# A change to a kernel

A Trainium2 kernel in raw Bass. Each change is traced through the code before it is run; then its result is given, and at the end why.

## The inputs

From the reference program:

~~~python
kernel_name = 'mk_xattn_seq_d1_seqx_r8_ae25a0'
~~~

The reference program's inputs, by name, type and shape:

~~~text
x: float32 [64, 64, 128]
ctx_768: float32 [64, 64, 96]
L0_xattn_Wq1: float32 [128, 1024]
L0_xattn_Wk1: float32 [128, 1024]
L0_xattn_Wv1: float32 [128, 1024]
L0_xattn_Wo1: float32 [1024, 128]
L0_xattn_bo1: float32 [128]
L0_xattn_Wq2: float32 [128, 1024]
L0_xattn_Wk2: float32 [96, 1024]
L0_xattn_Wv2: float32 [96, 1024]
L0_xattn_Wo2: float32 [1024, 128]
L0_xattn_bo2: float32 [128]
L0_xattn_Wp: float32 [128, 1024]
L0_xattn_bp: float32 [1024]
L0_xattn_Wf: float32 [512, 128]
L0_xattn_bf: float32 [128]
L0_xattn_g1: float32 [128]
L0_xattn_b1: float32 [128]
L0_xattn_g2: float32 [128]
L0_xattn_b2: float32 [128]
L0_xattn_g3: float32 [128]
L0_xattn_b3: float32 [128]
~~~

## The kernel

This version passes the check below. Parts that the changes do not touch are left out, as marked.

~~~python
import concourse.bass as bass
from concourse import mybir
from concourse.alu_op_type import AluOpType as ALU
from contextlib import ExitStack
def xattn_block(nc, x, ctx_in, Wq1, Wk1, Wv1, Wo1, bo1, Wq2, Wk2, Wv2, Wo2, bo2, Wp, bp, Wf, bf,
                g1, b1, g2, b2, g3, b3, out):
    f32 = mybir.dt.float32
    f32r = mybir.dt.float32r
    ACT = mybir.ActivationFunctionType
    AX = mybir.AxisListType
    B, N, D = x.shape
    DC = ctx_in.shape[2]
    INNER = Wq1.shape[1]
    DH = 64
    H = INNER // DH
    HP = H // 2
    FF = Wf.shape[0]
    GB = 4
    PP = GB // 2
    GT = GB * N
    NG = B // GB
    NPAIR = B // 2
    SCALE = DH ** -0.5
    EPS = 1e-5
    HALF = H // 2 * N
    TF = H * GT // 512
    NCH = FF // 128
    PARTS = ((0, 0), (1, 0), (0, 1))
    DK = (D, DC)
    A2, FFK = NG, 2 * NG
    KEND = 3 * NG
    stack = ExitStack()
    with stack:
        def sb(name, shape, dt=f32):
            return stack.enter_context(nc.sbuf_tensor(name, shape, dt))
        def sem(name):
            return stack.enter_context(nc.semaphore(name))
        xs = sb("xs", [128, NPAIR, D])
        ident = sb("ident", [128, 128])
        AW = [[sb(f"AW{a}{s}", [128, H, D], f32r) for s in "hl"] for a in range(2)]
        OW = [[sb(f"OW{a}{s}", [128, H, D], f32r) for s in "hl"] for a in range(2)]
        wp_raw = sb("wp_raw", [128, 2 * FF])
        wf_raw = sb("wf_raw", [128, NCH, D])
        gam = sb("gam", [128, 3, D])
        bet = sb("bet", [128, 3, D])
        bo_col = sb("bo_col", [128, 3])
        bp_col = sb("bp_col", [128, 2 * NCH])
        xt = [[sb(f"xt{k}{s}", [128, PP, 4 * 64], f32r) for s in "hl"] for k in range(2)]
        kd = [[sb(f"kd{k}{s}", [128, GB, 128], f32r) for s in "hl"] for k in range(2)]
        kn = sb("kn", [128, PP, D])
        cx = [sb(f"cx{k}", [128, GB, DC]) for k in range(2)]
        ct = [sb(f"ct{s}", [128, GT], f32r) for s in "hl"]
        P = [sb(f"P{p}", [128, H * N]) for p in range(PP)]
        pt = sb("pt", [128, HP, 2, 128], f32r)
        xz = sb("xz", [128, PP, D])
        xg = sb("xg", [128, PP, D])
        xn = sb("xn", [128, PP, D])
        oT = sb("oT", [128, GT])
        stats = sb("stats", [128, PP, 6])
# ... lines 60 to 66 left out
        nmx = sb("nmx", [128, H])
        sm = sb("sm", [128, PP, H])
        rs = sb("rs", [128, PP, H])
        with ExitStack() as region:
            def rb(name, shape, dt=f32):
                return region.enter_context(nc.sbuf_tensor(name, shape, dt))
            wst, wT, wo_st = [], [], []
            for a in range(2):
                wst.append([rb(f"wst{a}{w}", [128, INNER]) for w in "kqv"])
                wT.append([rb(f"wT{a}{w}", [128, HP, 128]) for w in "kq"])
                if a == 1:
                    wo_st.append(rb("wo_st1", [128, HP, D]))
                    wT[1].append(rb("wT1v", [128, HP, 128]))
                else:
                    wo_st.append(P[0][:, :].rearrange("p (h d) -> p h d", h=HP))
                    wT[0].append(P[1][:, :].rearrange("p (h d) -> p h d", h=HP))
                    rb("spare", [128, 2 * GB * H * N - 5 * INNER])
        with ExitStack() as region:
            T = [rb(f"T{s}", [128, GB, H, N], f32r) for s in "hl"]
            U = [rb(f"U{s}", [128, H, GT], f32r) for s in "hl"]
        with ExitStack() as region:
            wp = [rb(f"wp{s}", [128, 2 * FF], f32r) for s in "hl"]
            wf = [rb(f"wf{s}", [128, NCH, D], f32r) for s in "hl"]
            gel = rb("gel", [128, NCH, GT])
            yf = [rb(f"yf{k}", [128, NCH, GT]) for k in range(2)]
            yh = [[rb(f"y{k}{s}", [128, NCH, GT], f32r) for s in "hl"] for k in range(2)]
        ps_s = [stack.enter_context(nc.psum_tensor(f"ps_s{i}", [128, 512], f32)) for i in range(2)]
        ring = [stack.enter_context(nc.psum_tensor(f"ring{i}", [128, 512], f32)) for i in range(5)]
        ps_m = stack.enter_context(nc.psum_tensor("ps_m", [128, 512], f32))
# ... lines 96 to 118 left out
        xt_lo = sem("xt_lo")
        ct_hi = sem("ct_hi")
        ct_lo = sem("ct_lo")
# ... lines 122 to 133 left out
        pt_fill = sem("pt_fill")
# ... lines 135 to 138 left out
        u_lo = sem("u_lo")
        o_fill = sem("o_fill")
# ... lines 141 to 153 left out
        def batches(t):
            return t[:, :, :].rearrange("d p (q c) -> d p q c", c=64)[:, :, 0:4:3, :]
        def pairs(K):
            return xs[:, bass.ds(PP * K, PP), :]
        def phase(K, a):
            return K // NG if isinstance(K, int) else a
        def steps(eng, step, before_last=None):
            step(0, 0, None)
            with eng.Fori(0, 6) as i:
                for c in range(2):
                    step(2 * i + (c + 1), (c + 1) % 2, 0)
            for J in range(13, 17):
                step(J, J % 2, None)
            with eng.Fori(0, 6) as i:
                for c in range(2):
                    step(2 * i + (c + 17), (c + 1) % 2, 1)
            step(29, 1, None)
            step(30, 0, None)
            if before_last:
                before_last()
            step(31, 1, None)
        def known(J):
            return J if isinstance(J, int) else NG // 2
        def prep_plan(a):
            first = (0, 1, 8, 9)
            return ([("T", 4 * q, wT[a][w]) for w in range(3) for q in range(2)]
                    + [("A", n, AW[a]) for n in first] + [("O", n, OW[a]) for n in first])
        def DKW(a, i):
            return (DK[a], D, DK[a])[i // 2]
        def first_t_bank(K, i):
            return (10 + i if K == 0 else 36 + i) % 5
        def prep_bank(m):
            return ring[(m if m < 10 else 8 + m) % 5]
        def u_bank(p, c):
            return ring[((2 if p == 0 else 16) + c) % 5]
        def u_src(p, c, a):
            return u_bank(p, c)[0:DK[a], :].rearrange("d (h n) -> d h n", n=N)
        def u_dst(s, p, c, a):
            t = 128 * p + 64 * (c // 2)
            return U[s][0:DK[a], c % 2:H:2, t:t + N]
        block = stack.enter_context(nc.Block())
        @block.sync
        def _(sp):
            xv = x.rearrange("(t b) n d -> (b n) t d", b=2)
            ov = out.rearrange("(t b) n d -> (b n) t d", b=2)
            def load_w(a, w, src):
                if w == 3:
                    sp.dma_start(wo_st[a][:, :, :], src.rearrange("(h p) d -> p h d", p=128)).then_inc(w_in[a][w], 16)
                else:
                    sp.dma_start(wst[a][w][0:src.shape[0], :], src).then_inc(w_in[a][w], 16)
            def load_x(g):
                sp.dma_start(xs[:, PP * g:PP * g + PP, :], xv[:, PP * g:PP * g + PP, :]).then_inc(x_in[g], 16)
            def load_norm(n, g, b, done):
                sp.dma_start(gam[:, n, :], g.partition_broadcast(128)).then_inc(done, 16)
                sp.dma_start(bet[:, n, :], b.partition_broadcast(128)).then_inc(done, 16)
# ... lines 209 to 228 left out
            sp.dma_start(wf_raw[:, :, :], Wf.rearrange("(c p) d -> p c d", p=128)).then_inc(ff_in, 16)
            def load_context(k, buf, first):
                if not first:
                    sp.wait_ge(kd_ready, 8 * (k + A2 - 1))
                    sp.wait_ge(xt_fill, k + A2 - 1)
                src = ctx_in[bass.ds(GB * k, GB), :, :].rearrange("b s d -> s b d")
                for r in (0, 64):
                    sp.dma_start(cx[buf][r:r + 64, :, :], src).then_inc(cx_in[buf], 16)
            load_context(0, 0, True)
            load_context(1, 1, True)
# ... lines 239 to 241 left out
            def store(f):
                sp.wait_ge(fin_add, f + FFK + 1)
                sp.dma_start(ov[:, bass.ds(PP * f, PP), :], xs[:, bass.ds(PP * f, PP), :]).then_inc(out_st, 16)
# ... lines 245 to 248 left out
        def _(pool):
            pool.memset(ident[:, :], 0.0).then_inc(id_done, 1)
            pool.wait_ge(id_done, 1)
            pool.affine_select(out=ident[:, :], in_=ident[:, :], compare_op=ALU.not_equal, fill=1.0,
# ... lines 253 to 260 left out
            def inverse_std(K):
                pool.wait_ge(ln_var, 2 * K + 2)
                pool.tensor_tensor(veps[:, :], mv[:, :, 1], epsc[:, :], ALU.add).then_inc(eps_done, 1)
                pool.wait_ge(eps_done, K + 1)
                pool.tensor_tensor(rstd[:, :], veps[:, :], neghalf[:, :], ALU.pow).then_inc(ln_rstd, 1)
            def gain_offset(K, ln, first=False):
                pool.wait_ge(ln_z, 2 * K + 2)
                gb = gam[:, ln:ln + 1, :].broadcast_to([128, PP, D])
                bb = bet[:, ln:ln + 1, :].broadcast_to([128, PP, D])
                pool.tensor_tensor(xg[:, :, :], xz[:, :, :], gb, ALU.mult).then_inc(xg_done, 1)
                pool.wait_ge(xg_done, K + 1)
                if not first:
                    pool.wait_ge(xt_fill, K)
                pool.tensor_tensor(xn[:, :, :], xg[:, :, :], bb, ALU.add).then_inc(xn_ready, 1)
                if ln == 0:
                    key_hi(K, ln)
            def key_hi(K, ln):
                pool.tensor_tensor(kn[:, :, :].bitcast(f32r), xg[:, :, :],
                                   bet[:, ln:ln + 1, :].broadcast_to([128, PP, D]), ALU.add).then_inc(kn_hi, 1)
            def key_copies(K, buf, a, first=False):
                if not first and known(K) > 1:
                    pool.wait_ge(u_fill, 8 * K - 8)
                if a == 0:
                    pool.wait_ge(kn_hi, K + 1)
                    pool.wait_ge(xn_ready, K + 1)
                    hi, lo = [t[:, :, :].rearrange("r (p b) d -> r p b d", b=2) for t in kd[buf]]
                    n = 0
                    for b in range(2):
                        rows = slice(64 * b, 64 * b + 64)
                        off = bet[rows, 0:1, :].broadcast_to([64, PP, D])
                        for r in (0, 64):
                            pool.tensor_tensor(hi[r:r + 64, :, b, :], xg[rows, :, :], off, ALU.add)\
                                .then_inc(kd_ready, 1)
                            pool.wait_ge(kd_ready, 8 * K + (n + 1))
                            pool.tensor_tensor(lo[r:r + 64, :, b, :], xn[rows, :, :], kn[rows, :, :],
                                               ALU.subtract).then_inc(kd_ready, 1)
                            pool.wait_ge(kd_ready, 8 * K + (n + 2))
                            n += 2
                else:
                    k = K - A2
                    pool.wait_ge(cx_in[buf], 16 * (k - buf) + 32)
                    pool.tensor_tensor(kd[buf][0][:, :, 0:DC], cx[buf][:, :, :],
                                       one[:, :].unsqueeze(2).broadcast_to([128, GB, DC]), ALU.mult).then_inc(kd_hi, 1)
                    pool.wait_ge(kd_hi, k + 1)
                    pool.tensor_tensor(kd[buf][1][:, :, 0:DC], cx[buf][:, :, :],
                                       kd[buf][0][:, :, 0:DC].bitcast(f32), ALU.subtract).then_inc(kd_ready, 8)
            def normalise(K, p):
                pool.wait_ge(rs_done, 2 * K + p + 1)
                v = P[p][:, :].rearrange("r (h s) -> r h s", h=H)
                pool.tensor_tensor(v, v, rs[:, p, :].unsqueeze(2).broadcast_to([128, H, N]), ALU.mult).then_inc(p_norm, 1)
            def step(J, par, a):
                if known(J) < 31:
                    key_copies(J + 1, 1 - par, phase(J + 1, a))
                gain_offset(J + 2, phase(J + 2, a))
                if known(J) > 0:
                    normalise(J, 1)
                if known(J) < 31:
                    normalise(J + 1, 0)
                inverse_std(J + 3)
            inverse_std(0)
            pool.wait_ge(g_in, 32)
            gain_offset(0, 0, True)
# ... lines 323 to 326 left out
            pool.wait_ge(c_in, 128)
            normalise(0, 0)
            normalise(0, 1)
            def ff_weights():
                pool.wait_ge(ffw_hi, 2)
                pool.tensor_tensor(wp[1][:, :], wp_raw[:, :], wp[0][:, :].bitcast(f32),
                                   ALU.subtract).then_inc(ffw_lo, 1)
                pool.tensor_tensor(wf[1][:, :, :], wf_raw[:, :, :], wf[0][:, :, :].bitcast(f32),
                                   ALU.subtract).then_inc(ffw_lo, 1)
# ... lines 336 to 338 left out
            def y_rest(f, par):
                pool.wait_ge(y_hi, 2 * f + 2)
                h = slice(NCH // 2, NCH)
                pool.tensor_tensor(yh[par][1][:, h, :], yf[par][:, h, :], yh[par][0][:, h, :].bitcast(f32),
                                   ALU.subtract).then_inc(y_lo_2, 1)
# ... lines 344 to 359 left out
        def _(act):
            def prepare(a, banks):
                plan = prep_plan(a)
                for i in banks:
                    kind, n, dst = plan[i]
                    m = 14 * a + i
                    bank = prep_bank(m)
                    act.wait_ge(prep_fill, m + 1)
                    if kind == "T":
                        act.activation(dst[:, n:n + 2, 0:DKW(a, i)],
                                       bank[:, 0:2 * DKW(a, i)].rearrange("p (h d) -> p h d", h=2),
                                       ACT.Copy).then_inc(prep_a, 1)
                    else:
                        act.activation(dst[0][0:DK[a], n:n + 7:2, :],
                                       bank[0:DK[a], :].rearrange("p (h d) -> p h d", h=4),
                                       ACT.Copy).then_inc(prep_a, 1)
            def xt_half(K, par, a, first=False):
                act.wait_ge(xt_fill, K + 1)
                if not first:
                    act.wait_ge(s_fill, 4 * K - 4)
                act.activation(batches(xt[par][0]), ps_m[:, 0:GT].rearrange("d (p q c) -> d p q c", q=2, c=64),
                               ACT.Copy).then_inc(xt_hi, 1)
                if a == 1:
                    act.wait_ge(t_fill, 8 * K)
                    act.activation(ct[0][0:DC, :], ps_m[0:DC, GT:2 * GT], ACT.Copy).then_inc(ct_hi, 1)
            def t_half(K, a, first=False, banks=range(TF)):
                for i in banks:
                    act.wait_ge(t_fill, 8 * K + (i + 1))
                    if not first and i == 0:
                        act.wait_ge(s_fill, 4 * K)
                    bank = first_t_bank(K, i) if first == 1 or first == 2 else (8 + i) % 5
                    act.activation(T[0][:, :, 2 * i:2 * i + 2, :].rearrange("d b h s -> d h b s"),
                                   ring[bank][:, :].rearrange("d (h b s) -> d h b s", h=2, b=GB),
                                   ACT.Copy).then_inc(t_hi, 1)
            def exps_0(K, first=False):
                for h in range(H):
                    if h % HP == 0:
                        act.wait_ge(nmx_done, 2 * K + (h // HP + 1))
                    if h == 0 and not first:
                        act.wait_ge(pt_fill, 4 * K - 2)
                        act.wait_ge(rs_done, 2 * K - 1)
                    act.activation(P[0][:, N * h:N * h + N], ps_s[h // HP][:, N * (h % HP):N * (h % HP) + N],
                                   ACT.Exp, bias=nmx[:, h:h + 1], scale=SCALE,
                                   accum_out=sm[:, 0, h:h + 1]).then_inc(exp_0, 1)
            def exps_1(K, halves=(0, 1)):
                for h in halves:
                    act.wait_ge(s_sub, 2 * K + (h + 1))
                    v = P[1][:, HALF * h:HALF * h + HALF]
                    act.activation(v, v, ACT.Exp, scale=SCALE).then_inc(exp_1, 1)
            def pt_half(K, p, first=False):
                for q in range(2):
                    act.wait_ge(pt_fill, 4 * K + (2 * p + q + 1))
                    if q == 0 and not (first and p == 0):
                        act.wait_ge(u_fill, 8 * K + 4 * p)
                    src = ring[(6 * p + q) % 5][:, :].rearrange("r (h c) -> r h c", h=4)
                    for e, r in ((0, 0), (1, 64)):
                        act.activation(pt[r:r + 64, 4 * q:4 * q + 4, e, :], src[r:r + 64, :, :],
                                       ACT.Copy).then_inc(pt_hi, 1)
            def u_half(K, p, a, first=False):
                for c in range(4):
                    act.wait_ge(u_fill, 8 * K + (4 * p + c + 1))
                    if c == 0 and p == 0 and not first:
                        act.wait_ge(o_fill, K)
                    act.activation(u_dst(0, p, c, a), u_src(p, c, a), ACT.Copy).then_inc(u_hi, 1)
            def out_copy(K, a, src):
                act.wait_ge(o_fill, K + 1)
                if not (isinstance(K, int) and K == 0):
                    act.wait_ge(fin_fill, K)
                act.activation(oT[:, :], src, ACT.Identity, bias=bo_col[:, a:a + 1]).then_inc(o_out, 1)
            def step(J, par, a):
                pt_half(J, 0, known(J) == 0)
                if known(J) < 31:
                    exps_0(J + 1)
                if known(J) > 0:
                    out_copy(J - 1, phase(J - 1, a), ps_m[:, 0:GT])
                u_half(J, 0, phase(J, a), known(J) == 0)
                pt_half(J, 1)
                xt_half(J + 2, par, phase(J + 2, a))
                if known(J) < 31:
                    exps_1(J + 1, (0,))
                if known(J) < 30:
                    t_half(J + 2, phase(J + 2, a), banks=range(2))
                if known(J) < 31:
                    exps_1(J + 1, (1,))
                if known(J) < 30:
                    t_half(J + 2, phase(J + 2, a), banks=range(2, TF))
                u_half(J, 1, phase(J, a))
            prepare(0, range(10))
            act.wait_ge(consts, 7)
            xt_half(0, 0, 0, True)
            t_half(0, 0, 1)
            xt_half(1, 1, 0, True)
            prepare(0, range(10, 14))
            act.wait_ge(c_in, 128)
            exps_0(0, True)
            prepare(1, range(6))
            exps_1(0)
            prepare(1, range(6, 14))
            t_half(1, 0, 2)
            def ff_weights():
                act.wait_ge(ff_in, 32)
                act.wait_ge(s_fill, 4 * FFK)
                act.activation(wp[0][:, :], wp_raw[:, :], ACT.Copy).then_inc(ffw_hi, 1)
                act.activation(wf[0][:, :, :], wf_raw[:, :, :], ACT.Copy).then_inc(ffw_hi, 1)
            steps(act, step, ff_weights)
            def ff_xt(K, par):
                act.wait_ge(xt_fill, K + 1)
                act.activation(batches(xt[par][0]), ring[2][:, 0:GT].rearrange("d (p q c) -> d p q c", q=2, c=64),
                               ACT.Copy).then_inc(xt_hi, 1)
            def gelus(f, first=False):
                for c in range(NCH):
                    act.wait_ge(gate_fill, 2 * f + (c // 2 + 1))
                    if not first:
                        act.wait_ge(y_done, 4 * f - (3 - c))
                    act.activation(gel[:, c, :], ps_s[c // 2][:, GT * (c % 2):GT * (c % 2) + GT], ACT.Gelu,
                                   bias=bp_col[:, NCH + c:NCH + c + 1]).then_inc(gel_done, 1)
            def y_half(f, par):
                for i in range(2):
                    act.wait_ge(y_done, 4 * f + (2 * i + 2))
                    if i == 0:
                        act.wait_ge(o_fill, f + (FFK - 1))
                    h = slice(2 * i, 2 * i + 2)
                    act.activation(yh[par][0][:, h, :], yf[par][:, h, :], ACT.Copy).then_inc(y_hi, 1)
# ... lines 483 to 502 left out
        def _(dve):
            def prepare(a, banks):
                plan = prep_plan(a)
                for i in banks:
                    kind, n, dst = plan[i]
                    m = 14 * a + i
                    bank = prep_bank(m)
                    dve.wait_ge(prep_a, m + 1)
                    if kind == "T":
                        w = DKW(a, i)
                        dve.tensor_copy(dst[:, n + 2:n + 4, 0:w],
                                        bank[:, 2 * w:4 * w].rearrange("p (h d) -> p h d", h=2))\
                            .then_inc(prep_v, 1)
                    else:
                        dve.tensor_tensor(dst[1][0:DK[a], n:n + 7:2, :],
                                          bank[0:DK[a], :].rearrange("p (h d) -> p h d", h=4),
                                          dst[0][0:DK[a], n:n + 7:2, :].bitcast(f32), ALU.subtract)\
                            .then_inc(prep_v, 1)
            def xrow(K, a, p):
                return xs[:, bass.ds(PP * (K - a * NG) + p, 1), :].rearrange("r o d -> r (o d)")
            def norm_stats(K, a, first=False):
                if a > 0:
                    dve.wait_ge(fin_add, K - (NG - 1))
                for p in range(PP):
                    dve.bn_stats(stats[:, p, :], xrow(K, a, p)).then_inc(st_done, 1)
            def norm_aggregate(K):
                for p in range(PP):
                    dve.bn_aggr(mv[:, p, :], stats[:, p, :]).then_inc(ln_var, 1)
            def norm_apply(K, a, first=False):
                dve.wait_ge(ln_rstd, K + 1)
                if not first:
                    dve.wait_ge(xg_done, K)
                for p in range(PP):
                    dve.tensor_scalar(xz[:, p, :], xrow(K, a, p), mv[:, p, 0:1], rstd[:, p:p + 1],
                                      ALU.subtract, ALU.mult).then_inc(ln_z, 1)
            def xt_rest(K, par, a, src):
                dve.wait_ge(xt_hi, K + 1)
                if a == 1:
                    dve.wait_ge(ct_hi, K - (A2 - 1))
                dve.tensor_tensor(batches(xt[par][1]), src[:, 0:GT].rearrange("d (p q c) -> d p q c", q=2, c=64),
                                  batches(xt[par][0]).bitcast(f32),
                                  ALU.subtract).then_inc(xt_lo, 1)
                if a == 1:
                    dve.tensor_tensor(ct[1][0:DC, :], ps_m[0:DC, GT:2 * GT], ct[0][0:DC, :].bitcast(f32),
                                      ALU.subtract).then_inc(ct_lo, 1)
            def t_rest(K, first=0):
                for i in range(TF):
                    dve.wait_ge(t_hi, 8 * K + (i + 1))
                    bank = first_t_bank(K, i) if first else (8 + i) % 5
                    dst = [t[:, :, 2 * i:2 * i + 2, :].rearrange("d b h s -> d h b s") for t in T]
                    dve.tensor_tensor(dst[1], ring[bank][:, :].rearrange("d (h b s) -> d h b s", h=2, b=GB),
                                      dst[0].bitcast(f32), ALU.subtract).then_inc(t_lo, 1)
            def maxes_0(K, first=False):
                for h in range(2):
                    dve.wait_ge(s_fill, 4 * K + (h + 1))
                    m = mx[:, 0, HP * h:HP * h + HP]
                    dve.tensor_reduce(m, ps_s[h][:, :].rearrange("r (h s) -> r h s", s=N), AX.X,
                                      ALU.max).then_inc(mx_done, 1)
                    dve.wait_ge(mx_done, 4 * K + (h + 1))
                    if not first and h == 0:
                        dve.wait_ge(exp_0, H * K)
                    dve.tensor_scalar(nmx[:, HP * h:HP * h + HP], m, -SCALE, None, ALU.mult).then_inc(nmx_done, 1)
            def maxes_1(K, first=False):
                for h in range(2):
                    dve.wait_ge(s_fill, 4 * K + (h + 3))
                    v = ps_s[h][:, :].rearrange("r (h s) -> r h s", s=N)
                    m = mx[:, 1, HP * h:HP * h + HP]
                    dve.tensor_reduce(m, v, AX.X, ALU.max).then_inc(mx_done, 1)
                    dve.wait_ge(mx_done, 4 * K + (h + 3))
                    if not first:
                        dve.wait_ge(pt_fill, 4 * K)
                    dve.tensor_tensor(P[1][:, HALF * h:HALF * h + HALF].rearrange("r (h s) -> r h s", s=N), v,
                                      m.unsqueeze(2).broadcast_to([128, HP, N]), ALU.subtract).then_inc(s_sub, 1)
            def inverse_0(K):
                dve.wait_ge(exp_0, H * K + H)
                dve.reciprocal(rs[:, 0, :], sm[:, 0, :]).then_inc(rs_done, 1)
            def sums_1(K):
                dve.wait_ge(exp_1, 2 * K + 2)
                dve.tensor_reduce(sm[:, 1, :], P[1][:, :].rearrange("r (h s) -> r h s", s=N), AX.X,
                                  ALU.add).then_inc(sum_done, 1)
                dve.wait_ge(sum_done, K + 1)
                dve.reciprocal(rs[:, 1, :], sm[:, 1, :]).then_inc(rs_done, 1)
            def pt_rest(K, p):
                for q in range(2):
                    src = ring[(6 * p + q) % 5][:, :].rearrange("r (h c) -> r h c", h=4)
                    for e, r in ((0, 0), (1, 64)):
                        dve.wait_ge(pt_hi, 8 * K + (4 * p + 2 * q + e + 1))
                        dve.tensor_tensor(pt[64 - r:128 - r, 4 * q:4 * q + 4, e, :], src[r:r + 64, :, :],
                                          pt[r:r + 64, 4 * q:4 * q + 4, e, :].bitcast(f32),
                                          ALU.subtract).then_inc(pt_lo, 1)
            def u_rest(K, p, a, banks=range(4)):
                for c in banks:
                    dve.wait_ge(u_hi, 8 * K + (4 * p + c + 1))
                    dve.tensor_tensor(u_dst(1, p, c, a), u_src(p, c, a), u_dst(0, p, c, a).bitcast(f32),
                                      ALU.subtract).then_inc(u_lo, 1)
            def fin(K, a, src):
                dve.wait_ge(fin_fill, K + 1)
                v = pairs(K - a * NG)
                dve.tensor_tensor(v, src[:, 0:GT].rearrange("r (p d) -> r p d", p=PP), v, ALU.add)\
                    .then_inc(fin_add, 1)
            def step(J, par, a):
                if known(J) < 31:
                    maxes_0(J + 1)
                pt_rest(J, 0)
                if known(J) > 0:
                    sums_1(J)
                norm_stats(J + 3, phase(J + 3, a))
                dve.wait_ge(st_done, 2 * J + 8)
                if known(J) < 31:
                    inverse_0(J + 1)
                u_rest(J, 0, phase(J, a), range(2))
                norm_aggregate(J + 3)
                if known(J) > 0:
                    fin(J - 1, phase(J - 1, a), ps_m)
                u_rest(J, 0, phase(J, a), range(2, 4))
                pt_rest(J, 1)
                xt_rest(J + 2, par, phase(J + 2, a), ps_m)
                if known(J) < 31:
                    maxes_1(J + 1)
                if known(J) < 30:
                    t_rest(J + 2)
                norm_apply(J + 3, phase(J + 3, a))
                u_rest(J, 1, phase(J, a))
            def norm_first(g):
                dve.wait_ge(x_in[g], 16)
                norm_stats(g, 0)
                dve.wait_ge(st_done, 2 * g + 2)
                norm_aggregate(g)
            norm_first(0)
            prepare(0, range(1))
            norm_apply(0, 0, True)
            norm_first(1)
            prepare(0, range(1, 10))
            xt_rest(0, 0, 0, ps_m)
            norm_apply(1, 0)
            t_rest(0, 1)
            xt_rest(1, 1, 0, ps_m)
            prepare(0, range(10, 14))
            maxes_0(0, True)
            maxes_1(0, True)
            prepare(1, range(6))
            inverse_0(0)
            sums_1(0)
            norm_first(2)
            prepare(1, range(6, 14))
            norm_apply(2, 0)
            t_rest(1, 1)
            dve.wait_ge(x_in[3], 16)
            steps(dve, step)
            norm_stats(35, 2)
            dve.wait_ge(st_done, 2 * 35 + 2)
            norm_aggregate(35)
            def products(f, par, first=False):
                for c in range(NCH):
                    dve.wait_ge(gel_done, 4 * f + (c + 1))
                    dve.wait_ge(a_fill, 2 * f + (c // 2 + 1))
                    if not first and c == 0:
                        dve.wait_ge(y_hi, 2 * f - 2)
                        dve.wait_ge(y_lo, f - 1)
# ... lines 662 to 665 left out
            def y_rest(f, par):
                dve.wait_ge(y_hi, 2 * f + 1)
                h = slice(0, NCH // 2)
                dve.tensor_tensor(yh[par][1][:, h, :], yf[par][:, h, :], yh[par][0][:, h, :].bitcast(f32),
                                  ALU.subtract).then_inc(y_lo, 1)
# ... lines 671 to 700 left out
        def _(pe):
            def prepare(a, banks):
                plan = prep_plan(a)
                for i in banks:
                    kind, n, dst = plan[i]
                    m = 14 * a + i
                    if 10 <= m < 15:
                        pe.wait_ge(t_lo, m - 6)
                    elif m >= 5:
                        pe.wait_ge(prep_v, m - 4)
                    bank = prep_bank(m)
                    if kind == "T":
                        w = i // 2
                        pe.wait_ge(w_in[a][w], 16)
                        d = DKW(a, i)
                        for j in range(4):
                            last = pe.transpose(bank[:, d * j:d * j + d],
                                                wst[a][w][0:d, 128 * (n + j):128 * (n + j) + 128],
                                                ident[0:d, 0:d])
                    else:
                        if i == 6:
                            pe.wait_ge(prep_v, 14 * a + 4)
                        if i == 10:
                            pe.wait_ge(prep_v, 14 * a + 6)
                            pe.wait_ge(w_in[a][3], 16)
                        left = wT[a][0 if kind == "A" else 2]
                        right = wT[a][1] if kind == "A" else wo_st[a]
                        for j in range(4):
                            hp, r = (n + 2 * j) // 2, 64 * (n % 2)
                            last = pe.matmul(bank[0:DK[a], 128 * j:128 * j + 128], left[r:r + 64, hp, 0:DK[a]],
                                             right[r:r + 64, hp, :], start=True, stop=True)
                    last.then_inc(prep_fill, 1)
            def turn(K, par, a, bank, first=False):
                if a == 1:
                    k = K - A2
                    pe.wait_ge(cx_in[par], 16 * (k - par) + 32)
                pe.wait_ge(xn_ready, K + 1)
                if first:
                    if K > 0:
                        pe.wait_ge(xt_lo, K)
                else:
                    pe.wait_ge(fin_add, K - 2)
                for p in range(PP):
                    last = pe.transpose(bank[:, 128 * p:128 * p + 128], xn[:, p, :], ident[:, :])
                if a == 1:
                    for b in range(GB):
                        last = pe.transpose(bank[0:DC, GT + N * b:GT + N * b + N], cx[par][0:64, b, :],
                                            ident[0:64, 0:64])
                last.then_inc(xt_fill, 1)
            def t_products(K, par, a, first=0):
                pe.wait_ge(xt_lo, K + 1)
                if a == 1:
                    pe.wait_ge(ct_lo, K - (A2 - 1))
                mov = [batches(t) for t in xt[par]] if a == 0 else [t[0:DC, :] for t in ct]
                for i in range(TF):
                    if first:
                        bank = first_t_bank(K, i)
                        if i >= 5:
                            pe.wait_ge(t_lo, 8 * K + i - 4)
                        else:
                            pe.wait_ge(prep_v, (6 if K == 0 else 24) + i)
                    else:
                        bank = (8 + i) % 5
                        if i < 3:
                            pe.wait_ge(u_lo, 8 * (K - 2) + (i + 2))
                        elif i < 5:
                            pe.wait_ge(pt_lo, 8 * (K - 2) + 2 * i)
                        else:
                            pe.wait_ge(t_lo, 8 * K + (i - 4))
                    for j in range(2):
                        o = ring[bank][:, GT * j:GT * j + GT]
                        for n, (s, m) in enumerate(PARTS):
                            last = pe.matmul(o, AW[a][s][0:DK[a], 2 * i + j, :], mov[m],
                                             start=(n == 0), stop=(n == 2))
                    last.then_inc(t_fill, 1)
            def scores(K, p, par, first=False):
                if p == 0:
                    pe.wait_ge(t_lo, 8 * K + 8)
                for h in range(2):
                    if p == 1:
                        pe.wait_ge(exp_0, H * K + HP * (h + 1))
                    elif not first:
                        pe.wait_ge(s_sub, 2 * K + (h - 1))
                    n = 0
                    for b in range(2):
                        for s, m in PARTS:
                            last = pe.matmul(ps_s[h][:, :], xt[par][s][:, p, 128 * b:128 * b + 128],
                                             T[m][:, 2 * p + b, 8 * h:8 * h + 8, :].rearrange("d h s -> d (h s)"),
                                             start=(n == 0), stop=(n == 5))
                            n += 1
                    last.then_inc(s_fill, 1)
            def turn_softmax(K, p, with_t=True):
                pe.wait_ge(p_norm, 2 * K + (p + 1))
                if p == 0 and with_t:
                    pe.wait_ge(t_lo, 8 * K + 16)
                for q in range(2):
                    if p == 1 and q == 1:
                        pe.wait_ge(u_lo, 8 * K + 1)
                    if p == 0 and q == 1 and known(K) > 0:
                        pe.wait_ge(u_lo, 8 * K - 3)
                    for j in range(4):
                        hp = 4 * q + j
                        last = pe.transpose(ring[(6 * p + q) % 5][:, 128 * j:128 * j + 128],
                                            P[p][:, 128 * hp:128 * hp + 128], ident[:, :])
                    last.then_inc(pt_fill, 1)
            def u_products(K, p, par, a, with_t=True, banks=range(4)):
                pe.wait_ge(pt_lo, 8 * K + (4 * p + 4))
                pe.wait_ge(kd_ready, 8 * K + 8)
                for c in banks:
                    b, e = c // 2, c % 2
                    r = 64 * e
                    if p == 1:
                        if with_t:
                            pe.wait_ge(t_lo, 8 * (K + 2) + (c + 4))
                        elif c == 0:
                            pe.wait_ge(u_lo, 8 * K + 4)
                    o = u_src(p, c, a).rearrange("d h n -> d (h n)")
                    pe.matmul(o, kd[par][0][:, 2 * p + b, 0:DK[a]], pt[:, :, e, 64 * b:64 * b + 64],
                              start=True, stop=False)
                    last = pe.matmul(o, kd[par][1][r:r + 64, 2 * p + b, 0:DK[a]],
                                     pt[r:r + 64, :, e, 64 * b:64 * b + 64], start=False, stop=True)
                    last.then_inc(u_fill, 1)
            def out_products(K, a, turned=True):
                pe.wait_ge(u_lo, 8 * K + 8)
                pe.wait_ge(xt_lo, K + 3)
                if turned == 1:
                    pe.wait_ge(ct_lo, K - (A2 - 3))
                n = 0
                for h in range(H):
                    for s, m in PARTS:
                        last = pe.matmul(ps_m[:, 0:GT], OW[a][s][0:DK[a], h, :], U[m][0:DK[a], h, :],
                                         start=(n == 0), stop=(n == 3 * H - 1))
                        n += 1
                last.then_inc(o_fill, 1)
            def turn_back(K, bank):
                pe.wait_ge(o_out, K + 1)
                for p in range(PP):
                    last = pe.transpose(bank[:, 128 * p:128 * p + 128], oT[:, 128 * p:128 * p + 128], ident[:, :])
                last.then_inc(fin_fill, 1)
            def step(J, par, a):
                turn_softmax(J, 0, known(J) < 31)
                if known(J) < 31:
                    scores(J + 1, 0, 1 - par)
                if known(J) > 0:
                    out_products(J - 1, phase(J - 1, a), phase(J + 1, a))
                u_products(J, 0, par, phase(J, a), banks=range(2))
                if known(J) > 0:
                    turn_back(J - 1, ps_m)
                u_products(J, 0, par, phase(J, a), banks=range(2, 4))
                turn_softmax(J, 1)
                turn(J + 2, par, phase(J + 2, a), ps_m, known(J) == 0)
                if known(J) < 31:
                    scores(J + 1, 1, 1 - par)
                if known(J) < 30:
                    t_products(J + 2, par, phase(J + 2, a))
                if known(J) == 31:
                    up_products(0, 0, range(NCH), True)
                u_products(J, 1, par, phase(J, a), known(J) < 30)
            def up_products(f, par, chunks=range(2 * NCH), first=False):
                K = f + FFK
                if first:
                    pe.wait_ge(ffw_lo, 2)
                pe.wait_ge(xt_lo, K + 1)
                mov = [batches(t) for t in xt[par]]
                for c in chunks:
                    gate = c < NCH
                    i, j = (c % NCH) // 2, c % 2
                    if j == 0:
                        if gate and first:
                            pe.wait_ge(s_sub, 2 * FFK - 1 + i)
                        elif first:
                            pe.wait_ge(u_lo, 8 * FFK - 4 + i)
                        elif gate:
                            pe.wait_ge(gel_done, 4 * f - (2 - 2 * i))
                        else:
                            pe.wait_ge(y_done, 4 * f - (2 - 2 * i))
                    o = (ps_s if gate else ring)[i][:, GT * j:GT * j + GT]
                    col = 128 * (c % NCH) + (FF if gate else 0)
                    for n, (s, m) in enumerate(PARTS):
                        last = pe.matmul(o, wp[s][:, col:col + 128], mov[m], start=(n == 0), stop=(n == 2))
                    if j == 1:
                        last.then_inc(gate_fill if gate else a_fill, 1)
            def down_products(f, par):
                K = f + FFK
# ... lines 885 to 888 left out
                for c in range(NCH):
                    for s, m in PARTS:
                        last = pe.matmul(ring[3][:, 0:GT], wf[s][:, c, :], yh[par][m][:, c, :],
                                         start=(n == 0), stop=(n == 3 * NCH - 1))
                        n += 1
                last.then_inc(o_fill, 1)
            def ff_turn(K, first=False):
                pe.wait_ge(xn_ready, K + 1)
                if first:
                    pe.wait_ge(u_lo, 8 * FFK - 2)
                else:
                    pe.wait_ge(xt_lo, K)
                for p in range(PP):
                    last = pe.transpose(ring[2][:, 128 * p:128 * p + 128], xn[:, p, :], ident[:, :])
                last.then_inc(xt_fill, 1)
            def ff_step(f, par, up=True, turn=True, down=True):
                if up:
# ... lines 906 to 908 left out
                K = f + (FFK - 2)
# ... lines 910 to 939 left out
_INS = ["x", "ctx_768"] + [f"L0_xattn_{n}" for n in
        ("Wq1", "Wk1", "Wv1", "Wo1", "bo1", "Wq2", "Wk2", "Wv2", "Wo2", "bo2", "Wp", "bp", "Wf", "bf",
         "g1", "b1", "g2", "b2", "g3", "b3")]
def kernel(**inputs):
# ... lines 944 to 949 left out
    for name in _INS:
        a = _np.ascontiguousarray(inputs[name])
        arrays[f"in_{name}"] = a
        args.append(nc.dram_tensor(f"in_{name}", a.shape, _mybir.dt.from_np(a.dtype), kind="ExternalInput").ap())
    o = nc.dram_tensor("out", arrays["in_x"].shape, _mybir.dt.from_np(arrays["in_x"].dtype),
# ... lines 955 to 959 left out
~~~

## The check

Each version is built for the chip and then run in the instruction-level simulator with its race detector on. The run must end, and the outputs must be finite and agree with the reference within bounds. A version can fail by a data race, a semaphore race, a deadlock, NaN or inf, wrong values, a read of memory that it has not written, or a refusal by the build. The simulator fills memory that was never written with NaN and refuses most reads of bytes that still belong to an earlier tile. The race detector takes semaphore waits and drains, with what follows from them, as order. Queue order serves between TensorE's matmuls and transposes, except in the row-tile case below; on another engine it does not order a compute instruction's write after an earlier compute instruction's read, whatever the distance. It also counts as data races, when nothing orders them, two engines on one PSUM bank and 32-partition quadrant, reads included; two matmuls from different row tiles of one tiling mode into one bank and quadrant; and two Pool instructions in which different Q7 cores both read or both write the same 16 partitions, the cores being counted from each operand's start partition. A wait on an engine's compute instruction covers its earlier compute instructions. Most reads of SBUF or PSUM bytes last written under another tensor's name are refused, padding included.

## Change 1, to the kernel above

~~~diff
--- before.py
+++ after.py
@@ -50,7 +50,8 @@
         kn = sb("kn", [128, PP, D])
         cx = [sb(f"cx{k}", [128, GB, DC]) for k in range(2)]
         ct = [sb(f"ct{s}", [128, GT], f32r) for s in "hl"]
-        P = [sb(f"P{p}", [128, H * N]) for p in range(PP)]
+        P0 = sb("P0", [128, H * N])
+        P1 = [sb(f"P1{k}", [128, H * N]) for k in range(2)]
         pt = sb("pt", [128, HP, 2, 128], f32r)
         xz = sb("xz", [128, PP, D])
         xg = sb("xg", [128, PP, D])
@@ -78,8 +79,8 @@
                     wo_st.append(rb("wo_st1", [128, HP, D]))
                     wT[1].append(rb("wT1v", [128, HP, 128]))
                 else:
-                    wo_st.append(P[0][:, :].rearrange("p (h d) -> p h d", h=HP))
-                    wT[0].append(P[1][:, :].rearrange("p (h d) -> p h d", h=HP))
+                    wo_st.append(P0[:, :].rearrange("p (h d) -> p h d", h=HP))
+                    wT[0].append(P1[0][:, :].rearrange("p (h d) -> p h d", h=HP))
                     rb("spare", [128, 2 * GB * H * N - 5 * INNER])
         with ExitStack() as region:
             T = [rb(f"T{s}", [128, GB, H, N], f32r) for s in "hl"]
@@ -304,16 +305,16 @@
                     pool.wait_ge(kd_hi, k + 1)
                     pool.tensor_tensor(kd[buf][1][:, :, 0:DC], cx[buf][:, :, :],
                                        kd[buf][0][:, :, 0:DC].bitcast(f32), ALU.subtract).then_inc(kd_ready, 8)
-            def normalise(K, p):
+            def normalise(K, p, buf=0):
                 pool.wait_ge(rs_done, 2 * K + p + 1)
-                v = P[p][:, :].rearrange("r (h s) -> r h s", h=H)
+                v = (P1[buf] if p else P0)[:, :].rearrange("r (h s) -> r h s", h=H)
                 pool.tensor_tensor(v, v, rs[:, p, :].unsqueeze(2).broadcast_to([128, H, N]), ALU.mult).then_inc(p_norm, 1)
             def step(J, par, a):
                 if known(J) < 31:
                     key_copies(J + 1, 1 - par, phase(J + 1, a))
                 gain_offset(J + 2, phase(J + 2, a))
                 if known(J) > 0:
-                    normalise(J, 1)
+                    normalise(J, 1, par)
                 if known(J) < 31:
                     normalise(J + 1, 0)
                 inverse_std(J + 3)
@@ -382,8 +383,8 @@
                 if a == 1:
                     act.wait_ge(t_fill, 8 * K)
                     act.activation(ct[0][0:DC, :], ps_m[0:DC, GT:2 * GT], ACT.Copy).then_inc(ct_hi, 1)
-            def t_half(K, a, first=False, banks=range(TF)):
-                for i in banks:
+            def t_half(K, a, first=False):
+                for i in range(TF):
                     act.wait_ge(t_fill, 8 * K + (i + 1))
                     if not first and i == 0:
                         act.wait_ge(s_fill, 4 * K)
@@ -398,13 +399,13 @@
                     if h == 0 and not first:
                         act.wait_ge(pt_fill, 4 * K - 2)
                         act.wait_ge(rs_done, 2 * K - 1)
-                    act.activation(P[0][:, N * h:N * h + N], ps_s[h // HP][:, N * (h % HP):N * (h % HP) + N],
+                    act.activation(P0[:, N * h:N * h + N], ps_s[h // HP][:, N * (h % HP):N * (h % HP) + N],
                                    ACT.Exp, bias=nmx[:, h:h + 1], scale=SCALE,
                                    accum_out=sm[:, 0, h:h + 1]).then_inc(exp_0, 1)
-            def exps_1(K, halves=(0, 1)):
-                for h in halves:
+            def exps_1(K, buf):
+                for h in range(2):
                     act.wait_ge(s_sub, 2 * K + (h + 1))
-                    v = P[1][:, HALF * h:HALF * h + HALF]
+                    v = P1[buf][:, HALF * h:HALF * h + HALF]
                     act.activation(v, v, ACT.Exp, scale=SCALE).then_inc(exp_1, 1)
             def pt_half(K, p, first=False):
                 for q in range(2):
@@ -430,19 +431,14 @@
                 pt_half(J, 0, known(J) == 0)
                 if known(J) < 31:
                     exps_0(J + 1)
+                    exps_1(J + 1, 1 - par)
                 if known(J) > 0:
                     out_copy(J - 1, phase(J - 1, a), ps_m[:, 0:GT])
                 u_half(J, 0, phase(J, a), known(J) == 0)
+                xt_half(J + 2, par, phase(J + 2, a))
                 pt_half(J, 1)
-                xt_half(J + 2, par, phase(J + 2, a))
-                if known(J) < 31:
-                    exps_1(J + 1, (0,))
                 if known(J) < 30:
-                    t_half(J + 2, phase(J + 2, a), banks=range(2))
-                if known(J) < 31:
-                    exps_1(J + 1, (1,))
-                if known(J) < 30:
-                    t_half(J + 2, phase(J + 2, a), banks=range(2, TF))
+                    t_half(J + 2, phase(J + 2, a))
                 u_half(J, 1, phase(J, a))
             prepare(0, range(10))
             act.wait_ge(consts, 7)
@@ -453,7 +449,7 @@
             act.wait_ge(c_in, 128)
             exps_0(0, True)
             prepare(1, range(6))
-            exps_1(0)
+            exps_1(0, 0)
             prepare(1, range(6, 14))
             t_half(1, 0, 2)
             def ff_weights():
@@ -562,23 +558,23 @@
                     if not first and h == 0:
                         dve.wait_ge(exp_0, H * K)
                     dve.tensor_scalar(nmx[:, HP * h:HP * h + HP], m, -SCALE, None, ALU.mult).then_inc(nmx_done, 1)
-            def maxes_1(K, first=False):
+            def maxes_1(K, buf):
                 for h in range(2):
                     dve.wait_ge(s_fill, 4 * K + (h + 3))
                     v = ps_s[h][:, :].rearrange("r (h s) -> r h s", s=N)
                     m = mx[:, 1, HP * h:HP * h + HP]
                     dve.tensor_reduce(m, v, AX.X, ALU.max).then_inc(mx_done, 1)
                     dve.wait_ge(mx_done, 4 * K + (h + 3))
-                    if not first:
-                        dve.wait_ge(pt_fill, 4 * K)
-                    dve.tensor_tensor(P[1][:, HALF * h:HALF * h + HALF].rearrange("r (h s) -> r h s", s=N), v,
+                    if known(K) > 1:
+                        dve.wait_ge(pt_fill, 4 * K - 4)
+                    dve.tensor_tensor(P1[buf][:, HALF * h:HALF * h + HALF].rearrange("r (h s) -> r h s", s=N), v,
                                       m.unsqueeze(2).broadcast_to([128, HP, N]), ALU.subtract).then_inc(s_sub, 1)
             def inverse_0(K):
                 dve.wait_ge(exp_0, H * K + H)
                 dve.reciprocal(rs[:, 0, :], sm[:, 0, :]).then_inc(rs_done, 1)
-            def sums_1(K):
+            def sums_1(K, buf):
                 dve.wait_ge(exp_1, 2 * K + 2)
-                dve.tensor_reduce(sm[:, 1, :], P[1][:, :].rearrange("r (h s) -> r h s", s=N), AX.X,
+                dve.tensor_reduce(sm[:, 1, :], P1[buf][:, :].rearrange("r (h s) -> r h s", s=N), AX.X,
                                   ALU.add).then_inc(sum_done, 1)
                 dve.wait_ge(sum_done, K + 1)
                 dve.reciprocal(rs[:, 1, :], sm[:, 1, :]).then_inc(rs_done, 1)
@@ -603,25 +599,25 @@
             def step(J, par, a):
                 if known(J) < 31:
                     maxes_0(J + 1)
+                norm_apply(J + 2, phase(J + 2, a))
                 pt_rest(J, 0)
                 if known(J) > 0:
-                    sums_1(J)
+                    sums_1(J, par)
                 norm_stats(J + 3, phase(J + 3, a))
                 dve.wait_ge(st_done, 2 * J + 8)
                 if known(J) < 31:
                     inverse_0(J + 1)
+                norm_aggregate(J + 3)
+                if known(J) < 31:
+                    maxes_1(J + 1, 1 - par)
                 u_rest(J, 0, phase(J, a), range(2))
-                norm_aggregate(J + 3)
                 if known(J) > 0:
                     fin(J - 1, phase(J - 1, a), ps_m)
                 u_rest(J, 0, phase(J, a), range(2, 4))
+                xt_rest(J + 2, par, phase(J + 2, a), ps_m)
                 pt_rest(J, 1)
-                xt_rest(J + 2, par, phase(J + 2, a), ps_m)
-                if known(J) < 31:
-                    maxes_1(J + 1)
                 if known(J) < 30:
                     t_rest(J + 2)
-                norm_apply(J + 3, phase(J + 3, a))
                 u_rest(J, 1, phase(J, a))
             def norm_first(g):
                 dve.wait_ge(x_in[g], 16)
@@ -639,16 +635,16 @@
             xt_rest(1, 1, 0, ps_m)
             prepare(0, range(10, 14))
             maxes_0(0, True)
-            maxes_1(0, True)
+            maxes_1(0, 0)
             prepare(1, range(6))
             inverse_0(0)
-            sums_1(0)
+            sums_1(0, 0)
             norm_first(2)
             prepare(1, range(6, 14))
-            norm_apply(2, 0)
             t_rest(1, 1)
             dve.wait_ge(x_in[3], 16)
             steps(dve, step)
+            norm_apply(34, 2)
             norm_stats(35, 2)
             dve.wait_ge(st_done, 2 * 35 + 2)
             norm_aggregate(35)
@@ -789,7 +785,7 @@
                                              start=(n == 0), stop=(n == 5))
                             n += 1
                     last.then_inc(s_fill, 1)
-            def turn_softmax(K, p, with_t=True):
+            def turn_softmax(K, p, buf=0, with_t=True):
                 pe.wait_ge(p_norm, 2 * K + (p + 1))
                 if p == 0 and with_t:
                     pe.wait_ge(t_lo, 8 * K + 16)
@@ -801,7 +797,7 @@
                     for j in range(4):
                         hp = 4 * q + j
                         last = pe.transpose(ring[(6 * p + q) % 5][:, 128 * j:128 * j + 128],
-                                            P[p][:, 128 * hp:128 * hp + 128], ident[:, :])
+                                            (P1[buf] if p else P0)[:, 128 * hp:128 * hp + 128], ident[:, :])
                     last.then_inc(pt_fill, 1)
             def u_products(K, p, par, a, with_t=True, banks=range(4)):
                 pe.wait_ge(pt_lo, 8 * K + (4 * p + 4))
@@ -820,41 +816,43 @@
                     last = pe.matmul(o, kd[par][1][r:r + 64, 2 * p + b, 0:DK[a]],
                                      pt[r:r + 64, :, e, 64 * b:64 * b + 64], start=False, stop=True)
                     last.then_inc(u_fill, 1)
-            def out_products(K, a, turned=True):
-                pe.wait_ge(u_lo, 8 * K + 8)
-                pe.wait_ge(xt_lo, K + 3)
-                if turned == 1:
-                    pe.wait_ge(ct_lo, K - (A2 - 3))
-                n = 0
-                for h in range(H):
+            def out_products(K, a, turned, heads=range(H)):
+                if heads[0] == 0:
+                    pe.wait_ge(u_lo, 8 * K + 8)
+                    pe.wait_ge(xt_lo, K + 3)
+                    if turned == 1:
+                        pe.wait_ge(ct_lo, K - (A2 - 3))
+                n = 3 * heads[0]
+                for h in heads:
                     for s, m in PARTS:
                         last = pe.matmul(ps_m[:, 0:GT], OW[a][s][0:DK[a], h, :], U[m][0:DK[a], h, :],
                                          start=(n == 0), stop=(n == 3 * H - 1))
                         n += 1
-                last.then_inc(o_fill, 1)
+                if heads[-1] == H - 1:
+                    last.then_inc(o_fill, 1)
             def turn_back(K, bank):
                 pe.wait_ge(o_out, K + 1)
                 for p in range(PP):
                     last = pe.transpose(bank[:, 128 * p:128 * p + 128], oT[:, 128 * p:128 * p + 128], ident[:, :])
                 last.then_inc(fin_fill, 1)
             def step(J, par, a):
-                turn_softmax(J, 0, known(J) < 31)
+                turn_softmax(J, 0, with_t=known(J) < 31)
                 if known(J) < 31:
                     scores(J + 1, 0, 1 - par)
                 if known(J) > 0:
-                    out_products(J - 1, phase(J - 1, a), phase(J + 1, a))
+                    out_products(J - 1, phase(J - 1, a), phase(J + 1, a), range(H // 2))
+                if known(J) < 31:
+                    scores(J + 1, 1, 1 - par)
+                if known(J) > 0:
+                    out_products(J - 1, phase(J - 1, a), phase(J + 1, a), range(H // 2, H))
                 u_products(J, 0, par, phase(J, a), banks=range(2))
                 if known(J) > 0:
                     turn_back(J - 1, ps_m)
                 u_products(J, 0, par, phase(J, a), banks=range(2, 4))
-                turn_softmax(J, 1)
                 turn(J + 2, par, phase(J + 2, a), ps_m, known(J) == 0)
-                if known(J) < 31:
-                    scores(J + 1, 1, 1 - par)
+                turn_softmax(J, 1, par)
                 if known(J) < 30:
                     t_products(J + 2, par, phase(J + 2, a))
-                if known(J) == 31:
-                    up_products(0, 0, range(NCH), True)
                 u_products(J, 1, par, phase(J, a), known(J) < 30)
             def up_products(f, par, chunks=range(2 * NCH), first=False):
                 K = f + FFK
~~~

### Trace

1. The diff, in order.
 - Allocation: `P` becomes `P0`, `P1[0]`, `P1[1]`; one more [128, H*N] f32 tensor. Staging aliases move to `P0` and `P1[0]`.
 - Pool `normalise` gets `buf`.
 - ACT: `t_half` whole; `exps_1(K, buf)` moves to directly after `exps_0`; `xt_half` moves before `pt_half(J, 1)`.
 - DVE: `maxes_1` waits `pt_fill >= 4K-4` and moves before `u_rest`; `norm_apply(J+2)` moves to the front of the step; `xt_rest` moves before `pt_rest(J,1)`; `norm_apply(2,0)` removed from the prologue, `norm_apply(34, 2)` added after the steps.
 - PE: `out_products` split by heads around `scores(J+1, 1)`; `turn` before `turn_softmax(J,1)`; the `up_products(0, 0, range(NCH), True)` call at J = 31 is removed.

2. Sizes. From GB=4, `128*b` slices and GT=256 (N=64), H=16: TF = 16*256/512 = 8, which fits `t_fill, 8 * K`. H*N = 1024, so the new tensor takes 4096 B per partition. The SBUF total needs lines 60–66 and the value of FF, so only a partial sum is possible. With D=128, NCH=4, FF=512: xs 32 pairs*512 = 16384; ident 512; AW 4*8192 = 32768; OW 32768; wp_raw 4096; wf_raw 2048; gam, bet 3072; xt 4*2048 = 8192; kd 4*2048 = 8192; kn 1024; cx (DC=64 by `cx[par][0:64, b, :]` transposed into DC rows; the name "ctx_768" does not fix it) at most 2*2048; ct 2048; P 12288; pt 8*2*128*4 = 8192; xz, xg, xn 3072; oT 1024. That is near 140 KiB. The region T and U is 2*16384 + 2*16384 = 65536. Sum: 16384+512+32768+32768+4096+2048+3072+8192+8192+1024+4096+2048+12288+8192+3072+1024 = 139776, plus 65536 = 205312, plus small tensors. The Trainium skill's SBUF page gives about 208 KiB usable = 212992 B. Margin about 7 KiB before stats, bo_col, sm and rs (about 320 B) and the few left-out lines. It fits on these terms.

3. Do the three regions alias rightly? The first region holds `rb("spare", [128, 2 * GB * H * N - 5 * INNER])`, unchanged in size, and neither alias target is inside a region. `wT[0]` value product now reads `P1[0]`, first reused by `maxes_1(0, 0)`, whose scores wait `t_lo, 8` and follow the preparation on PE. The ordering there is as for the old `P[1]`.

4. `P1` parity. Unit K uses buffer K%2: `maxes_1(J+1, 1-par)`, `exps_1(J+1, 1-par)`, `sums_1(J, par)`, `normalise(J,1,par)`, `turn_softmax(J,1,par)`. `steps` gives J=13 par 1, loop two J=17 par (0+1)%2=1, J=30 par 0, J=31 par 1. All agree. Prologue `normalise(0, 1)` uses buf 0, and `turn_softmax(0,1,0)` reads it.

5. Write after read on `P1`: `maxes_1(K)` overwrites the buffer of K-2. `pt_fill` counts 4 per unit, so unit K-2's last fill is 4(K-1) = 4K-4. The wait covers it. For K=1 the buffer `P1[1]` is fresh; `known(K) > 1` skips. In the loops `known(J+1)` with symbolic J returns NG//2; `KEND`, FFK=32 give NG=16, so 8 > 1 and the wait is emitted.

6. `ps_s` reuse: `scores(K,1)` waits `exp_0, H*K + HP*(h+1)`. It also overwrites banks read by `maxes_0`, done before the exp via `nmx`. `scores(K+1,0)` waits `s_sub, 2(K+1)+(h-1)` = 2K+1, 2K+2. Fine.

7. Deadlock at the new early `scores(J+1, 1)`? PE waits exp_0 of J+1 from ACT `exps_0(J+1)`, after `pt_half(J,0)`, which needs pt_fill from `turn_softmax(J,0)`. `exps_0` waits `pt_fill >= 4(J+1)-2 = 4J+2`: given. `rs_done >= 2(J+1)-1 = 2J+1`: `inverse_0(J)` done earlier. OK. ACT `exps_1(J+1)` then waits s_sub 2J+3, 2J+4, from DVE `maxes_1(J+1)`.

8. DVE order before `maxes_1(J+1)`: `maxes_0(J+1)`, `norm_apply(J+2)`, `pt_rest(J,0)`, `sums_1(J)` (exp_1 2J+2, done by ACT the previous step), `norm_stats(J+3)`, `inverse_0(J+1)` (exp_0 16J+32), `norm_aggregate`. `norm_apply(J+2)` waits `ln_rstd >= J+3`, from Pool `inverse_std(J+2)`, last in step J-1, and `xg_done >= J+2`, from `gain_offset(J+1)` in Pool step J-1. Pool step J-1 contains `normalise(J-1,1)` needing `rs_done 2J`, given by `sums_1(J-1)` in DVE step J-1, and `normalise(J,0)` needing `2J+1`, `inverse_0(J)` in step J-1. Also `key_copies(J)` waits `u_fill, 8J-8`, i.e. unit J-2 complete. `gain_offset(J+1)` waits `xt_fill, J+1` = turn(J), past. No cycle.

9. Pool step J now: `gain_offset(J+2)` waits ln_z 2J+6 from `norm_apply(J+2)` at the front of DVE step J, after `maxes_0(J+1)`. `maxes_0` needs `scores(J+1,0)`, which PE issues after `turn_softmax(J,0)`, which waits `p_norm, 2J+1`. Pool normalise order is (J-1,1),(J,0) in step J-1: both earlier. But `key_copies(J+1)` waits `u_fill, 8J`: units up to J-1 complete, PE step J-1. Fine. `normalise(J,1)` then waits sums_1(J). Fine. `inverse_std(J+3)` needs ln_var.

10. `norm_stats(J+3)` overwrites `stats`, last read by `norm_aggregate(J+2)` on DVE in step J-1. Off TensorE, a compute instruction's write after an earlier same-engine compute instruction's read is not queue-ordered in the detector. `norm_apply(J+2)` waits `ln_rstd J+3`, which Pool raises after `ln_var >= 2(J+2)+2`, covering that aggregate. `norm_aggregate(J+3)` overwrites `mv` read by `norm_apply(J+2)`: nothing in between on Pool names ln_z directly toward DVE, so what orders it? Old order placed `norm_apply(J+3)` at the end of step J and `norm_aggregate(J+4)` in the next. Now DVE's waits between them, in step J, include: `pt_hi`, `exp_1`, `st_done >= 2J+8`, `exp_0`. `st_done` is raised by `norm_stats(J+3)`, DVE instructions issued after `norm_apply(J+2)`; a wait on an engine's compute instruction covers its earlier compute instructions. So it is closed by `dve.wait_ge(st_done, 2 * J + 8)`. Pool `inverse_std(J+3)` overwriting `rstd`, read by `norm_apply(J+2)`: Pool's `gain_offset(J+2)` waits ln_z first. Closed.

11. `xz` is overwritten by `norm_apply(J+2)` behind `xg_done J+2`. `xs` of a > 0: `norm_apply(K)` reads rows written by `fin_add`; `norm_stats(K)` waited `fin_add, K-15` a step earlier. `fin(J-1)` writes pairs J-1; in phase one, `norm_stats(J+3)` at J+3=16, J=13, waits fin_add 1, unit 0, done at step 1. `phase` for symbolic J: loop two starts J=17 with a=1, `phase(J+2, 1)` for J 17..28 gives units 19..30, right. Loop one units 3..14 in phase 0. But `norm_stats(J+3)` up to J=12 is 15, phase 0; J=28 gives 31, phase 1. Right. `norm_apply(34,2)` closes the sequence: step 31 applies 33, and `inverse_std(34)` in Pool step 31. Pool's `gain_offset(34)` is in a left-out tail; `ln_z` reaches the same counts.

12. Prologue: `norm_apply(2,0)` moved to step 0, after `maxes_0(1)`. PE step 0 `turn(2)` waits xn_ready 3, from Pool step 0 `gain_offset(2)`. Does the Pool prologue (lines 323–326) include `gain_offset(2)`? Step 0 does `gain_offset(J+2)` itself, so no. `norm_first(2)`'s aggregate overwrites `mv`: its `st_done` wait covers `norm_apply(1)`. `inverse_std(2)` sits in the left-out Pool lines, before the normalises or so, unchanged.

13. `ps_m` through a step. `out_products(J-1)` fills 0:GT; ACT `out_copy` reads; `turn_back` writes after o_out; DVE `fin` reads; `turn` waits `fin_add, K-2` = J, i.e. fin(J-1). ACT `xt_half` and DVE `xt_rest` follow by xt_fill and xt_hi. Next `out_products(J)` waits `xt_lo, J+3`. Split halves: the second half has no wait, and `scores` writes other banks between. Does a start=True in another bank disturb? The zero region is the one bank. Group stays whole: n runs 0..23, 24..47. Closed.

14. ACT ordering: `exps_1(J+1)` now precedes `out_copy(J-1)`. PE issues `scores(J+1,1)` before the second half of `out_products`, so it needs only exp_0; s_sub needs DVE `maxes_1`, which is ahead of `u_rest(J,0)` and `fin`. No cycle. DVE `u_rest` needs u_hi, after ACT `exps_1`. PE `out_products(J-1)` first half waits `u_lo 8J`, from step J-1. Fine. `maxes_1` wait `pt_fill >= 4J`: all of unit J-1. Past.

15. PE `turn(J+2)` waits fin_add J, then `turn_softmax(J,1)` q=1 waits `u_lo, 8J+1`. ACT: `u_half(J,0)`, `xt_half(J+2)`, then `pt_half(J,1)`. DVE: `fin`, `u_rest` 2..4, `xt_rest`, `pt_rest(J,1)`. Same order. `xt_half` overwrites `xt[par][0]` behind `s_fill, 4K-4` = 4J+4: unit J's scores complete. `xt_rest` is behind xt_hi. `a == 1` reads `ct`: `t_fill, 8K` covers unit J+1's products, past; the DVE write of `ct[1]` follows ct_hi.

16. `t_half(J+2)` overwrites T, waiting `s_fill, 4K` = 4J+8: `scores(J+1,1)`, earlier now. Ring banks are used by `pt_half(J,1)` in banks 1, 2, `u` p=1 in 1..4,0 form, T from bank 3. `t_products` waits i<3 `u_lo, 8J+i+2` : bank 3,4,0 were u p=0 c=1,2,3 ((2+c)%5 = 3,4,0): c+1 = 2,3,4. Good. i=3,4 banks 1,2 by `pt_lo 8J+6, 8J+8`. Good. `turn_softmax(J,1)` q=0 into bank 6%5=1: last user is u(J-1) p=1 c=0 (16%5=1), or T(J+1)... `turn_softmax(J,0)` q=1 uses bank 1, read by `pt_rest(J,0)`; q=0 of p=1 has no direct wait. `u_products(J,0)` waits `pt_lo, 8J+4` on PE before. Closed. Bank 2 q=1: u p=0 c=0, `u_lo 8J+1`. Closed.

17. `turn_softmax(J,0)` q=0 bank 0: last u(J-1) p=1 c=4? c=3 is bank 19%5=4; T's bank (8+7)%5=0, covered by `t_lo, 8K+16`. At J=31, `with_t` false: last bank 0 use is u p=0 c=3 of J=30; PE passed `u_lo 8*30+4` in `u_products(30,1,..)` with `with_t` False. J=30 itself: `with_t` true, t_lo 8*30+16 = 256 = unit 31. Good.

18. The removed `up_products(0, 0, range(NCH), True)` at J=31. It signalled `gate_fill` twice and waited `ffw_lo`. If the tail then calls only the a-half chunks, `gate_fill` falls short. The tail lines 910–939 and `ff_step` 906–908 are not in this diff, so they stay as in the passing version. In the passing version every gate chunk of f=0 was issued at J=31, so the tail either omits them or repeats them. A repeat would have raised `gate_fill` twice too far: gelus f waits 2f+1, 2f+2, and would have met a later f's bank early. So on the printed counts the tail for f=0 must start at the `a` chunks, perhaps `range(NCH, 2 * NCH)`.

19. With that, after the change `gate_fill` is two short. `gelus(0)` waits `gate_fill, 1`, next met only by `up_products(1)`. That waits `gel_done, 4*1 - 2` = 2, raised only by `gelus(0)`. So PE waits on ACT and ACT on PE. The parameter `chunks=range(2 * NCH)` has a default, and the only printed caller with chunks is the removed one; `first` would be wanted for `u_lo, 8*FFK-4+i` when the tail issues the second half: `elif first` needs first=True for the a-chunks, hence a second call exists in the tail.

20. Weighing. The buffer, parity, bank and counter moves close: the riskiest new access, `maxes_1` writing `P1[buf]`, is closed by `dve.wait_ge(pt_fill, 4 * K - 4)`. The removed gate call leaves `gate_fill` without its first two increments, and no added line supplies them; the tail that issues the rest is left out, so a doubt remains. The forecast is a hang at the start of the feed-forward, ACT on `gate_fill >= 1` and PE on `gel_done >= 2`.

Verdict before the run: it deadlocks (chance of passing: 17 in 100).

### Result

The version deadlocked.

~~~text
DeadlockException: Deadlock detected!
simulate(): machine quiescent with 49 timeline(s) still parked — deadlock:
  core 0 I-2031: parked on SemWait { wait: SyncWait { sync_type: semaphore, id: 161, ant_name: Some("gate_fill"), wait_mode: sem_ge_imm, wait_value: Some(1), wait_reg: None }, receive_overhead_ns: 8 }
  core 0 I-3771: parked on SemWait { wait: SyncWait { sync_type: semaphore, id: 162, ant_name: Some("gel_done"), wait_mode: sem_ge_imm, wait_value: Some(1), wait_reg: None }, receive_overhead_ns: 11 }
  core 0 I-651: parked on SemWait { wait: SyncWait { sync_type: semaphore, id: 123, ant_name: Some("ln_var"), wait_mode: sem_ge_imm, wait_value: Some(74), wait_reg: None }, receive_overhead_ns: 35 }
[cut]
~~~

## Trying a fix

Steps 18 and 19 found it: ACT's `gelus(0)` is parked on `gate_fill` 1. The printed `gel_done` 1 is DVE's `products(0)`, not PE's 2; `ln_var` 74 is Pool's `inverse_std(36)`, downstream. The removed J = 31 call must return; the list is cut.

~~~diff
--- before.py
+++ after.py
@@ -854,4 +854,6 @@
                 if known(J) < 30:
                     t_products(J + 2, par, phase(J + 2, a))
+                if known(J) == 31:
+                    up_products(0, 0, range(NCH), True)
                 u_products(J, 1, par, phase(J, a), known(J) < 30)
             def up_products(f, par, chunks=range(2 * NCH), first=False):
~~~

The call supplies both missing `gate_fill` increments. Its waits are met without PE's step 31: `ffw_lo` 2 from `ff_weights`, `xt_lo` 33 from step 30, and `s_sub` 63 and 64, after which both `ps_s` banks are free. No space is added. The risk is a race in the reordered steps that the deadlock hid; the recounted orders of `rs`, `mv`, `xz` and `P1` hold, so a pass is likely. Chance of passing: 88 in 100.

The patched version passed the check.

The passing run confirms that the missing gate chunks were the fault; the patched version was not run on a chip. It cures the fault, adds no order beyond the restored call, and leaves the buffers and the reordering in place. "must return" overstates: the first-pass gate chunks must be issued, but another place on PE could serve. "downstream" is likely only, since the code around that wait is left out. That `ffw_lo` 2 comes without PE's step 31 rests on where Pool calls its `ff_weights`, which is in left-out lines; the pass shows that it comes in time. No other place needs mending.

## Why change 1 failed

The rule comes from the code: a wait for a count that has not been reached ends only if instructions that can still run raise the semaphore to it. Before the change, the call at J = 31 protected these lines: its `last.then_inc(gate_fill if gate else a_fill, 1)` signalled each pair of gate chunks. A chip would be harmed too; the Trainium skill's page on debugging hangs lists unsatisfiable semaphore waits as a cause.

The trace in hindsight. The first forecast, a deadlock, was right. Steps 18 and 19 decided it, inferring the tail from left-out lines; the result settles that no unseen instruction raises `gate_fill` before the stall. The run of change 1 already settles the space doubt of step 2, since a version is built before it is run. That step's "DC=64 by `cx[par][0:64, b, :]`" is unsupported, because 0:64 counts context rows while `DC` is `ctx_in.shape[2]`; its allowance of 2*2048 covers a `DC` of up to 128. Its "near 140 KiB" is loose: 139776 B is 136.5 KiB.

Step 16: "`u` p=1 in 1..4,0 form" is false: (16+c)%5 gives 1, 2, 3, 4.

Step 20: "PE on `gel_done >= 2`" is plausible but not among the printed message lines.

To carry over. When a change removes a call that issues work, list every semaphore the call raises and find another issuer for each count that a remaining wait needs.
